# A change to a kernel

A Trainium2 kernel in raw Bass for eight cores. Each change is traced through the code before it is run; then its result is given, and at the end why.

## The inputs

From the reference program:

~~~python
kernel_name = 'mk_decoder_preln_d1_seqx_r4_3db0e2'
~~~

The reference program's inputs, by name, type and shape, before any split over the cores:

~~~text
x: float32 [8, 512, 512]
ctx_2048: float32 [8, 64, 512]
itok_BxS_0_1023: int32 [8, 512]
L0_attn_wq: float32 [512, 512]
L0_attn_wk: float32 [512, 256]
L0_attn_wv: float32 [512, 256]
L0_attn_wo: float32 [512, 512]
L0_xattn_W_kvc: float32 [512, 128]
L0_xattn_W_dq: float32 [512, 192]
L0_xattn_W_uq: float32 [192, 2048]
L0_xattn_W_qr: float32 [192, 1024]
L0_xattn_W_uk: float32 [128, 2048]
L0_xattn_W_kr: float32 [128, 64]
L0_xattn_W_uv: float32 [128, 2048]
L0_xattn_W_o: float32 [2048, 512]
L0_ffn_w_gate: float32 [2048, 512]
L0_ffn_w_up: float32 [2048, 512]
L0_ffn_w_down: float32 [512, 2048]
~~~

## The kernel

This version passes the check below. Parts that the changes do not touch are left out, as marked.

~~~python
from contextlib import ExitStack
import concourse.bass as bass
from concourse import mybir
P = 128
F32 = mybir.dt.float32
F32R = mybir.dt.float32r
BF16 = mybir.dt.bfloat16
F8 = mybir.dt.float8e4
I32 = mybir.dt.int32
ALU = mybir.AluOpType
ACT = mybir.ActivationFunctionType
AX = mybir.AxisListType
NCORES = 8
S, D = 512, 512
NT, KC = S // P, D // P
H, G, HD = 16, 8, 32
HP = H // 2
LK, KVC, QC, R = 64, 128, 192, 64
QH = QC // 2
F = 2048
FC, FG = F // P, F // 512
EPS = 1e-5
NEG = -1e30
MAGIC = 12582912.0
# ... lines 25 to 28 left out
STACKED = 6 * 16
MAX_JOBS = [(4 * (n // 8) + 2 * (n % 2), n % 8 // 2, 2 + 2 * (n % 3)) for n in range(32)]
BESIDE = [("values", 0, 0), ("values", 0, 1), ("values", 1, 0), ("values", 1, 1),
          ("keys", 0, 0, 0), ("keys", 0, 0, 1), ("keys", 0, 1, 0), ("keys", 0, 1, 1),
          ("keys", 1, 0, 0), ("keys", 1, 0, 1), ("keys", 1, 1, 0), ("keys", 1, 1, 1),
          ("vT", 0, 0), ("vT", 0, 1), ("vT", 1, 0), ("vT", 1, 1),
          ("values", 2, 0), ("values", 2, 1), ("values", 3, 0), ("values", 3, 1),
# ... lines 36 to 43 stand in the diff
FRONT_BANK = [7, 6, 0, 7]
GATE_BANK = [1, 3, 1, 3]
UP_BANK = [2, 4, 2, 4]
HIDDEN_BANK = [5, 6, 5, 6]
DOWN_T_BANK = [[0, 7], [0, 7], [1, 3], [2, 4]]
DOWN_BANK = [0, 0, 0, 7]
# ... lines 50 to 59 stand in the diff
xt_lo had2_ps hcopy pair low_half high_half hid_sum hid_diff f2sc f2round f2int
f2int_tail f2intT_ps f2intT f2intT_tail down_ps y dve_step pool_step
""".split()
def block_kernel(nc, x, seg, ctxT, wq, wk, wv, wo, wkvc, wdq, wuqT, wqr, wuk, wkr2, wkrs2, wuv, wox,
                 gateT, upT, downT, had, rope_self, rope_cross, krope, iota, ident, out):
    ctx = ExitStack()
    with ctx:
        base, end = 16512, 229344
        at_byte = [base]
        def room(size):
            start = at_byte[0]
            at_byte[0] += (size + 31) // 32 * 32
            assert at_byte[0] <= end, at_byte[0] - end
            return start
        def place(name, shape, dt, offset=None):
            size = {F32: 4, F32R: 4, I32: 4, BF16: 2, F8: 1}[dt]
            for n in shape[1:]:
                size *= n
            return nc.alloc_sbuf_tensor_at(name, shape, dt, offset=room(size) if offset is None else offset)
        A_W = room(16384)
        wq_sb = place("wq_sb", [P, KC, D], F32, A_W)
# ... lines 81 to 87 stand in the diff
        parts = place("parts", [P, 4, S], F32R, A_ROT + 8192)
        had_sb = place("had_sb", [P, KC, D], F32R, A_ROT)
        down_w = place("down_w", [P, FC, D], F8, A_ROT + 8192)
        A_ROPE = room(4096)
        rope_sb = place("rope_sb", [P, 2, S], F32, A_ROPE)
        wdq_sb = place("wdq_sb", [P, KC, QC], F32, A_ROPE)
        ident_f = place("ident_f", [P, P], F32)
        ident_b = place("ident_b", [P, P], BF16)
# ... lines 96 to 110 left out
        xmax = place("xmax", [P, NT, H], F32)
        xsum = place("xsum", [P, NT, H], F32)
        xrec = place("xrec", [P, NT, H], F32)
        fs = place("fs", [P, NT, 8], F32)
        f2s = place("f2s", [P, NT, 8], F32)
        gmax = place("gmax", [P, NT, FG], F32)
        wabs = place("wabs", [P, 3, 4], F32)
# ... lines 118 to 123 stand in the diff
        A_AK = room(8192)
        ak0 = place("ak0", [QH, H * LK], F32, A_AK)
        ak1 = place("ak1", [QH, H * LK], F32, A_AK + 4096)
        kd = place("kd", [P, 2, P], F32)
        A_ST = room(32768)
        wst = place("wst", [P, KC * F], F32, A_ST)
        gate_w = place("gate_w", [P, KC, F], F8)
# ... lines 131 to 134 left out
        vw = place("vw", [P, NT, G * HD], F32, A_V)
# ... lines 136 to 153 left out
        krope_sb = place("krope_sb", [P, 4, LK], F32, A_VP + 4096)
        ktmp = place("ktmp", [P, 4, LK], F32, A_VP + 5120)
        wuk_sb = place("wuk_sb", [P, H, P], F32, A_P)
        wuv_sb = place("wuv_sb", [P, H, P], F32, A_P + 8192)
        wox_sb = [place(f"wox_sb{n}", [P, 2, D], F32, at) for n, at in enumerate(
# ... lines 159 to 165 stand in the diff
        ptx = [place(f"ptx{n}", [P, HP, P], F32R, (A_Q + 24576, A_W + 12288)[n]) for n in range(2)]
        ptx_lo = [place(f"ptx_lo{n}", [P, HP, P], F32R, A_XT + 4096 * n) for n in range(2)]
        qc = [place(f"qc{m}", [QH, S], F32R, A_Q + 28672 + 2048 * m) for m in range(2)]
        qc_lo = [place(f"qc_lo{m}", [QH, S], F32R, A_V + 2048 * m) for m in range(2)]
        wqr_hi = [place(f"wqr_hi{m}", [QH, H * R], F32R, A_K + 4096 * m) for m in range(2)]
        wqr_lo = [place(f"wqr_lo{m}", [QH, H * R], F32R, A_W + 8192 + 4096 * m) for m in range(2)]
        ak_hi = [place(f"ak_hi{m}", [QH, H * LK], F32R, A_W + 4096 * m) for m in range(2)]
# ... lines 173 to 190 left out
        f2qT = place("f2qT", [P, FC, P], BF16, A_Q + 28672)
        ps = ctx.enter_context(nc.psum_tensor("ps", [P, 8, 512], F32))
        sems = {n: ctx.enter_context(nc.semaphore(n)) for n in SEMAPHORES}
# ... lines 194 to 199 left out
        def transposed_ready(t, half):
            if t < 2:
                return "f2intT", 2 * t + half + 1
            return ("f2intT_tail", t - 1) if half else ("f2intT", t + 3)
        def wait_for(engine, name, count):
            engine.wait_ge(sems[name], count)
        @block.sync
        def _(sp):
            def load(name, *pairs):
                for dst, src in pairs:
                    sp.dma_start(dst, src).then_inc(sems[name], 16)
            def load_ffn(n, quarters=range(4)):
# ... lines 212 to 219 stand in the diff
                load(f"in_wox{p}", (wox_sb[p][:, :, :],
                                    wox[2 * P * p:2 * P * (p + 1), :].rearrange("(u p) n -> p u n", p=P)))
            def stack(j, half, done):
                dst = ks[:, 4 * half:4 * half + 4, :] if j == 0 else qs[:, G * (j - 1) + 4 * half:G * (j - 1) + 4 * half + 4, :]
                src = slice(64 * half, 64 * half + 64)
                kinds = (0, 0, 1) if j == 0 else (0, 1, 0)
                for kind in range(2):
                    sp.wait_ge(sems["rope_l" if kind else "rope_h"], 2 * j + 2)
                    for c in range(3):
                        if kinds[c] != kind:
                            continue
                        for odd in range(2):
                            r0 = 32 * c + 16 * odd
                            sp.dma_start(dst[r0:r0 + 16, :, :].bitcast(F32),
                                         parts_of[j][src, 2 * kind + odd, :].bitcast(F32)).then_inc(sems[done], 16)
# ... lines 235 to 259 left out
            sp.wait_ge(sems["kT_ps"], 2)
            load_wox(0)
            load_wox(1)
            sp.wait_ge(sems["vT_ps"], 2)
            load_wox(2)
            load_wox(3)
            sp.wait_ge(sems["ak_ps"], 4)
            load_ffn(0, (0,))
            sp.wait_ge(sems["rope_m"], 12)
            load_wox(4)
            sp.wait_ge(sems["v_ps"], NT)
            load_wox(5)
            load_ffn(0, (1,))
            sp.wait_ge(sems["stack2a"], STACKED)
            sp.wait_ge(sems["stack2b"], STACKED)
            load_ffn(0, (2,))
            load_wox(6)
            load_wox(7)
            load_ffn(0, (3,))
# ... lines 279 to 292 stand in the diff
                sp.dma_start(out[t * P:(t + 1) * P, :], xcur[:, t, :]).then_inc(sems["store"], 16)
            sp.wait_ge(sems["store"], 16 * NT)
        @block.tensor
        def _(pe):
            reader = {}
            def take(*banks):
                need = {}
                for b in banks:
                    if b in reader:
                        name, k = reader[b]
                        need[name] = max(need.get(name, k), k)
                for name, k in need.items():
                    pe.wait_ge(sems[name], k)
            def transposes_of_xn(n, b):
                pe.wait_ge(sems["xn"], n + 1)
                take(b)
                for c in range(KC):
                    mm = pe.transpose(ps[:, b, c * P:(c + 1) * P], xn[:, n % 2, c * P:(c + 1) * P], ident_f[:, :])
                mm.then_inc(sems["xt_ps"], 1)
                reader[b] = ("xt", n + 1) if n < 8 else ("xt_lo", n - 7)
            def warm_up(count, b):
                take(b)
                for _ in range(count):
                    pe.matmul(ps[:, b, 0:P], ones[:, :], ones[:, :], start=True, stop=True)
            def project_keys(odd, half):
                pe.wait_ge(sems["xt"], 2 * half + 2)
                pe.wait_ge(sems["in_wk"], 16)
                q = slice(256 * half, 256 * half + 256)
                for c in range(KC):
                    mm = pe.matmul(ps[:, 2 + odd, q], wk_sb[:, c, odd * P:(odd + 1) * P], xT[:, c, q],
                                   start=c == 0, stop=c == KC - 1)
                if half:
                    mm.then_inc(sems["proj"], 1)
                    reader[2 + odd] = ("rope_m", 4)
            def project(j, odds=(0, 1)):
                pe.wait_ge(sems["xq_lo"], 2)
                pe.wait_ge(sems["wq_lo" if j == 1 else "wq_lo2"], 1)
                for odd in odds:
                    b = 2 + 2 * j + odd
                    take(b)
                    cols = slice((2 * j - 2 + odd) * P, (2 * j - 1 + odd) * P)
# ... lines 334 to 338 left out
            def latent_context():
                pe.wait_ge(sems["in_ctx"], 80)
                for c in range(KC):
                    mm = pe.matmul(ps[:, 7, 0:LK], wkvc_sb[:, c, :], ctxT_sb[:, c, :], start=c == 0, stop=c == KC - 1)
                mm.then_inc(sems["kv_ps"], 1)
                reader[7] = ("kv", 1)
            def rotary_keys():
                pe.wait_ge(sems["kv"], 1)
                for v in range(2):
                    mm = pe.matmul(ps[:, 1, v * LK:(v + 1) * LK], wkr_sb[:, v, :], kvT[:, :], start=True, stop=True)
                mm.then_inc(sems["kr_ps"], 1)
                reader[1] = ("kr", 1)
            def by_heads(w, name, half, b, heads=range(8)):
                if 0 in heads:
                    pe.wait_ge(sems["in_wuk" if name == "kT" else "in_wuv"], 16)
                    take(b)
                for u in heads:
                    mm = pe.matmul(ps[:, b, u * LK:(u + 1) * LK], w[:, 8 * half + u, :], kvT[:, :], start=True, stop=True)
                if 7 in heads:
                    mm.then_inc(sems[name + "_ps"], 1)
                    reader[b] = (name, half + 1)
            def keys_of_latent_queries(half, m, heads):
                lo, hi = ((0, QH), (QH, QC))[m]
                if heads == 0:
                    pe.wait_ge(sems[f"in_wuqT{half}"], 16)
                    pe.wait_ge(sems["kT"], half + 1)
# ... lines 365 to 372 left out
            def values_to_outputs(p, b):
                if p == 0:
                    pe.wait_ge(sems["vT"], 2)
                pe.wait_ge(sems[f"in_wox{p}"], 16)
                take(b)
                for u in range(2):
                    mm = pe.matmul(ps[64 * u:64 * u + 64, b, :], vT[:, 2 * p + u, :], wox_sb[p][:, u, :],
                                   start=True, stop=True, tile_position=(0, 64 * u))
                mm.then_inc(sems["vo_ps"], 1)
                reader[b] = ("vo", p + 1)
            def sum_weights(n):
                pe.wait_ge(sems["wabs"], 4 * n + 4)
                b = TOTAL_BANK[n]
                take(b)
                pe.matmul(ps[:, b, 0:4], ones[:, :], wabs[:, n, :], start=True, stop=True).then_inc(sems["wtot_ps"], 1)
                reader[b] = ("wtot", n + 1)
            def values(t, chunks=range(KC)):
                b = t % 2
                if 0 in chunks:
                    pe.wait_ge(sems["in_wv"], 16)
                    take(b)
                for c in chunks:
                    mm = pe.matmul(ps[:, b, 0:G * HD], xT[:, c, t * P:(t + 1) * P], wv_sb[:, c, :],
                                   start=c == 0, stop=c == KC - 1)
                if KC - 1 in chunks:
                    mm.then_inc(sems["v_ps"], 1)
                    reader[b] = ("vw", t + 1)
            def scores_for_max(n):
                h, t, b0 = MAX_JOBS[n]
                take(b0, b0 + 1)
                for u in range(2):
                    mm = pe.matmul(ps[:, b0 + u, :], qs[0:96, h + u, t * P:(t + 1) * P], ks[0:96, h // 2, :],
                                   start=True, stop=True)
                    reader[b0 + u] = ("smax", n + 1)
                mm.then_inc(sems["smax_ps"], 1)
            def maxima_to_rows(hg):
                pe.wait_ge(sems["nms"], hg + 1)
                take(0)
                for t in range(NT):
                    mm = pe.transpose(ps[0:H, 0, t * P:(t + 1) * P], negsplit[:, hg, t, :].bitcast(F32), ident_f[:, :])
                mm.then_inc(sems["nmt_ps"], 1)
                reader[0] = ("nmt", hg + 1)
            def scores(j):
                pair, kt, b0 = 2 * (j // 8) + j % 2, j % 8 // 2, 2 + 2 * (j % 2)
                take(b0, b0 + 1)
                for u in range(2):
                    mm = pe.matmul(ps[:, b0 + u, :], ks[0:98, pair, kt * P:(kt + 1) * P], qs[0:98, 2 * pair + u, :],
                                   start=True, stop=True)
                    reader[b0 + u] = ("probs", j + 1)
                mm.then_inc(sems["st_ps"], 1)
            def weigh(c, kt):
# ... lines 424 to 434 left out
            def denominators(c, part=0, parts=1):
# ... lines 436 to 440 left out
                for strip in range(4):
                    cols = slice(512 * (strip % 2), 512 * (strip % 2) + 512)
# ... lines 443 to 446 left out
                    mm.then_inc(sems["den"], 1)
                    reader[b] = ("at", c + 1)
            def project_out(t, chunks):
                take(t + 2)
                for c in chunks:
                    mm = pe.matmul(ps[:, t + 2, :], aT[:, c, t * P:(t + 1) * P], wo_sb[:, c, :],
                                   start=c == 0, stop=c == KC - 1)
                if KC - 1 in chunks:
                    mm.then_inc(sems["wo_ps"], 1)
                    reader[t + 2] = ("x1", t + 1)
                else:
                    reader.pop(t + 2, None)
            def latent_queries(half):
# ... lines 460 to 474 left out
            def rope_queries(half):
                pe.wait_ge(sems["qc"], 2 * half + 2)
                pe.wait_ge(sems["qc_lo"], 2 * half + 2)
                pe.wait_ge(sems["wqr_lo"], 2)
                for p in range(HP):
# ... lines 480 to 483 left out
                    cols = slice(p * P, (p + 1) * P)
# ... lines 485 to 489 left out
            def cross_scores(t):
# ... lines 491 to 493 left out
                for hb in range(2):
                    b = 4 + 2 * (t % 2) + hb
                    take(b)
                    cols = slice(512 * hb, 512 * hb + 512)
                    for k in range(2):
                        three_products(ps[:, b, :], qc[k][:, q], qc_lo[k][:, q], ak_hi[k][:, cols], ak_lo[k][:, cols], k == 0)
                    for u in range(4):
                        p = 4 * hb + u
                        pe.wait_ge(sems["xcs"], HP * (t // 2) + p + 1)
# ... lines 503 to 507 left out
            def cross_transposes(t):
                pe.wait_ge(sems["xprob"], t + 1)
                for hb in range(2):
                    take(hb)
                    for u in range(4):
                        p = 4 * hb + u
                        mm = pe.transpose(ps[:, hb, u * P:(u + 1) * P],
                                          ex[:, t % 2, 2 * p:2 * p + 2, :].rearrange("p h k -> p (h k)"), ident_f[:, :])
                    mm.then_inc(sems["pt_ps"], 1)
                    reader[hb] = ("ptx_lo", 2 * t + hb + 1)
            def cross_out(t, pairs=range(HP)):
                b = 2 + t % 2
                if 0 in pairs:
# ... lines 521 to 523 left out
                    pe.wait_ge(sems["vp_lo"], HP)
# ... lines 525 to 530 left out
            def ffn_rotate(t):
                b = FRONT_BANK[t]
                take(b)
                pe.wait_ge(sems["xt"], 8 + t + 1)
                for c in range(KC):
                    pe.matmul(ps[:, b, :], xT3[:, c, :], had_sb[:, c, :], start=c == 0, stop=False)
                    mm = pe.matmul(ps[:, b, :], xT3_lo[:, c, :], had_sb[:, c, :], start=False, stop=c == KC - 1)
                mm.then_inc(sems["had_ps"], 1)
                reader[b] = ("fround", t + 1)
            def ffn_integers(t):
# ... lines 541 to 550 left out
            def ffn_gate_up(t, groups):
                pe.wait_ge(sems["fintT"], t + 1)
                for g in groups:
                    for b, w, sem, user in ((GATE_BANK[g], gate_w, "gate_ps", "sg"), (UP_BANK[g], up_w, "up_ps", "hid")):
# ... lines 555 to 572 left out
            def ffn_down_transposes(t, halves):
                for half in halves:
                    b = DOWN_T_BANK[t][half]
                    take(b)
                    wait_for(pe, *integers_ready(t, half))
                    for c in range(8):
                        k = 8 * half + c
                        mm = pe.transpose(ps[:, b, :].bitcast(BF16)[:, c * P:(c + 1) * P],
                                          f2q[:, t % 2, k * P:(k + 1) * P], ident_b[:, :])
                    mm.then_inc(sems["f2intT_ps"], 1)
# ... lines 583 to 707 stand in the diff
                if 1 <= t <= NT:
                    ffn_hidden_rotate(t - 1, (2, 3))
                if t + 1 < NT:
                    ffn_integers(t + 1)
                if t + 2 < NT:
                    transposes_of_xn(8 + t + 2, FRONT_BANK[t + 2])
# ... lines 714 to 725 left out
        def _(act):
            def copy_out(name, k, to, b, cols=512):
                act.wait_ge(sems[name + "_ps"], k)
                act.copy(to, ps[0:to.shape[0], b, 0:cols]).then_inc(sems[name], 1)
            def evacuate_xt(n, b, to):
                act.wait_ge(sems["xt_ps"], n + 1)
                act.copy(to, ps[:, b, :].rearrange("p (c q) -> p c q", c=KC)).then_inc(sems["xt"], 1)
            def high_parts(j):
                for odd in range(2):
                    act.wait_ge(sems["rope_c"], 2 * j + odd + 1)
                    act.copy(parts_of[j][:, odd, :], rot[:, 2 * odd, :]).then_inc(sems["rope_h"], 1)
            def signs(n, quarter):
                act.wait_ge(sems[f"in_ffn{quarter}"], 16 * (n + 1))
                cols = slice(F * quarter, F * (quarter + 1))
# ... lines 740 to 749 stand in the diff
            def values(t):
                act.wait_ge(sems["v_ps"], t + 1)
                act.copy(vw[:, t, :], ps[:, t % 2, 0:G * HD]).then_inc(sems["vw"], 1)
            def maxima(hg):
                act.wait_ge(sems["nmt_ps"], hg + 1)
                if hg:
                    act.wait_ge(sems["rows_in"], 32)
                act.copy(rows[:, :], ps[0:H, 0, :]).then_inc(sems["nmt"], 1)
            def exponentials(j):
                act.wait_ge(sems["st_ps"], j + 1)
# ... lines 760 to 780 left out
            def ffn_round(t):
# ... lines 782 to 787 left out
                act.activation(fq[:, :], fv[:, :], ACT.Copy, bias=-MAGIC).then_inc(sems["fint"], 1)
# ... lines 789 to 810 left out
            def ffn_round2(t):
                act.wait_ge(sems["f2sc"], t + 1)
                for half in range(2):
                    if t > 2:
                        wait_for(act, *integers_ready(t - 1, half))
                    cols = slice(1024 * half, 1024 * half + 1024)
                    act.activation(fv2[:, cols], hy[t % 2][:, 8 * half:8 * half + 8, :].rearrange("p u q -> p (u q)"),
                                   ACT.Copy, bias=MAGIC, scale=f2s[:, t, 2:3]).then_inc(sems["f2round"], 1)
            def ffn_integers2(t):
                for half in range(2) if t < 2 else (1,):
                    cols = slice(1024 * half, 1024 * half + 1024)
# ... lines 822 to 824 left out
                    act.activation(f2q[:, t % 2, cols], fv2[:, cols], ACT.Copy, bias=-MAGIC).then_inc(sems["f2int"], 1)
            def ffn_int2T(t):
                for half in range(2) if t < 2 else (0,):
                    act.wait_ge(sems["f2intT_ps"], 2 * t + half + 1)
                    if t:
                        act.wait_ge(sems["down_ps"], t)
                    act.copy(f2qT[:, 8 * half:8 * half + 8, :].rearrange("p c q -> p (c q)"),
                             ps[:, DOWN_T_BANK[t][half], :].bitcast(BF16)).then_inc(sems["f2intT"], 1)
            act.wait_ge(sems["in_ident"], 16)
            act.copy(ident_b[:, :], ident_f[:, :]).then_inc(sems["ident_b"], 1)
            for t in range(NT):
# ... lines 836 to 838 left out
                act.copy(xq_hi[:, :, q], xT[:, :, q]).then_inc(sems["xq_hi"], 1)
            act.wait_ge(sems["in_wq"], 16)
            for half in range(2):
                cols = slice(256 * half, 256 * half + 256)
                act.copy(wq_hi[:, :, cols], wq_sb[:, :, cols]).then_inc(sems["wq_hi"], 1)
# ... lines 844 to 849 left out
            for n in range(32):
# ... lines 851 to 859 left out
                elif work == "outputs":
                    p = which[0]
                    if p == 0:
                        act.wait_ge(sems["kd"], 4)
                        act.wait_ge(sems["stack1a"], STACKED)
                        act.wait_ge(sems["stack1b"], STACKED)
                    copy_out("vo", p + 1, vp[:, p, :], p % 2)
# ... lines 867 to 889 stand in the diff
                for t in (2 * half, 2 * half + 1):
                    evacuate_xt(4 + t, 4 + t % 2, xT[:, :, t * P:(t + 1) * P])
                if half:
                    act.wait_ge(sems["wo_ps"], NT)
                    for m in range(2):
                        act.copy(ak_hi[m][:, :], (ak0, ak1)[m][:, :]).then_inc(sems["ak_hi"], 1)
                    signs_and_sums(1, 3)
                for m in range(2):
                    act.wait_ge(sems["dq_ps"], 2 * half + m + 1)
                    act.copy(qc[m][:, 256 * half:256 * half + 256], ps[0:QH, 6 + m, 0:256]).then_inc(sems["qc"], 1)
            for p in range(HP):
                act.copy(vp_hi[:, p, :], vp[:, p, :]).then_inc(sems["vp_hi"], 1)
            act.wait_ge(sems["den"], KC)
# ... lines 903 to 942 left out
        def _(dve):
            steps = [0]
            def step(ins):
                steps[0] += 1
                ins.then_inc(sems["dve_step"], 1)
# ... lines 948 to 959 left out
            def context_keys():
# ... lines 961 to 968 left out
                for v in range(2):
                    for u in range(2):
                        q = slice(64 * u, 64 * u + 64)
                        dve.tensor_tensor(kd[q, v, q], ktmp[q, 2 * v, :], ktmp[q, 2 * v + 1, :], ALU.add
                                          ).then_inc(sems["kd"], 1)
            def thresholds(n):
                dve.wait_ge(sems["wtot_ps"], n + 1)
                dve.tensor_reduce(wsum[:, n:n + 1], ps[:, TOTAL_BANK[n], 0:4], AX.X, ALU.add).then_inc(sems["wtot"], 1)
# ... lines 977 to 989 stand in the diff
                for v in (0, 2, 1, 3):
                    dve.wait_ge(sems["proj"], 2 * j + v % 2 + 1)
                    dve.tensor_tensor(rot[:, v, :], ps[:, 2 + 2 * j + v % 2, :], rope_sb[:, (v + v // 2) % 2, :],
                                      ALU.mult).then_inc(sems["rope_m"], 1)
            def combine(j):
                dve.wait_ge(sems["rope_m"], 4 * j + 4)
                dve.tensor_tensor(rot[:, 0, :], rot[:, 0, :], rot[:, 1, :], ALU.subtract).then_inc(sems["rope_c"], 1)
                dve.tensor_tensor(rot[:, 2, :], rot[:, 2, :], rot[:, 3, :], ALU.add).then_inc(sems["rope_c"], 1)
            def low_parts(j):
                to = parts_of[j]
                for odd in range(2):
                    dve.wait_ge(sems["rope_h"], 2 * j + odd + 1)
                    dve.tensor_tensor(to[:, 2 + odd, :], rot[:, 2 * odd, :], to[:, odd, :].bitcast(F32),
                                      ALU.subtract).then_inc(sems["rope_l"], 1)
# ... lines 1004 to 1015 left out
            def sum_probabilities(n):
                first, second = (pt[(4 * n + m) % 8][:, :] for m in (1, 3))
                total = psum[:, 1, :]
                if n % 2:
# ... lines 1020 to 1024 left out
                    dve.tensor_tensor(total, total, second, ALU.add).then_inc(sems["high_sum"], 1)
                    return
                dve.wait_ge(sems["probs"], 4 * n + 4)
                if n:
                    dve.wait_ge(sems["den"], n // 2)
                else:
                    dve.wait_ge(sems["stack0b"], STACKED)
                dve.tensor_tensor(total, first, second, ALU.add).then_inc(sems["high_sum"], 1)
            def copy_outputs(p):
                dve.wait_ge(sems["vo_ps"], p + 1)
                dve.tensor_copy(vp[:, p, :], ps[:, 1, :]).then_inc(sems["vo"], 1)
            def normalise_heads(c):
                dve.wait_ge(sems["pv"], 4 * c + 4)
                dve.wait_ge(sems["den"], c + 1)
                if c:
                    dve.wait_ge(sems["at"], c)
                b = WEIGHED[c]
                step(dve.reciprocal(rcp[:, :], ps[:, b + 1, :]))
                settle()
                dve.tensor_tensor(aT[:, c, :], ps[:, b, :], rcp[:, :], ALU.mult).then_inc(sems["at"], 1)
            def rotate_queries(half):
                if half:
                    dve.wait_ge(sems["sc_ps"], 2)
                else:
                    dve.wait_ge(sems["in_rope_x"], 16)
# ... lines 1050 to 1070 left out
            def mask_and_centre(t):
# ... lines 1072 to 1078 left out
                dve.tensor_tensor(e, ps[:, b0:b0 + 2, :].rearrange("p b (h k) -> p (b h) k", k=LK),
                                  maskt[:, t:t + 1, :].broadcast_to([P, H, LK]), ALU.add).then_inc(sems["masked"], 1)
# ... lines 1081 to 1085 left out
            def denominators(t):
                dve.wait_ge(sems["xexp"], t + 1)
                step(dve.tensor_reduce(xsum[:, t, :], ex[:, t % 2, :, :], AX.X, ALU.add))
                settle()
                dve.reciprocal(xrec[:, t, :], xsum[:, t, :]).then_inc(sems["xden"], 1)
# ... lines 1091 to 1126 left out
            def hidden(t, g):
# ... lines 1128 to 1132 left out
                dve.tensor_tensor(hid[t % 2][:, 4 * g:4 * g + 4, :].rearrange("p u q -> p (u q)"), sgate[:, n % 2, :],
                                  ps[:, UP_BANK[g], :], ALU.mult).then_inc(sems["hid"], 1)
            def pair(t, half):
# ... lines 1136 to 1140 left out
                dve.tensor_tensor(a, a, bank, ALU.add).then_inc(sems["pair"], 1)
# ... lines 1142 to 1185 left out
            def ffn_int2T(t):
                dve.wait_ge(sems["f2intT_ps"], 2 * t + 2)
                dve.wait_ge(sems["down_ps"], t)
                dve.tensor_copy(f2qT[:, 8:16, :].rearrange("p c q -> p (c q)"), ps[:, DOWN_T_BANK[t][1], :].bitcast(BF16)
                                ).then_inc(sems["f2intT_tail"], 1)
            def ffn_out(t):
                dve.wait_ge(sems["down_ps"], t + 1)
                dve.scalar_tensor_tensor(xcur[:, t, :], ps[:, DOWN_BANK[t], :], f2s[:, t, 5:6], xcur[:, t, :],
                                         ALU.mult, ALU.add).then_inc(sems["y"], 1)
# ... lines 1195 to 1214 left out
            low_parts(1)
            context_keys()
            rotate(2)
            combine(2)
            low_parts(2)
            for n in range(32):
                maximum(n)
# ... lines 1222 to 1239 stand in the diff
                dve.wait_ge(sems["x1"], t + 1)
                ln_stats(4 + t, xcur[:, t, :])
# ... lines 1242 to 1248 stand in the diff
            thresholds(1)
            for quarter in range(2):
                ternary(1, quarter)
            mask_and_centre(0)
            ternary(1, 2)
# ... lines 1254 to 1326 left out
        def _(pool):
            steps = [0]
            def step(ins):
                steps[0] += 1
                ins.then_inc(sems["pool_step"], 1)
            def settle():
                pool.wait_ge(sems["pool_step"], steps[0])
            def rsqrt(n):
                pool.wait_ge(sems["mv"], n + 1)
                step(pool.tensor_scalar(vare[:, n:n + 1], mv[:, n, 1:2], EPS, None, ALU.add))
                settle()
# ... lines 1338 to 1343 stand in the diff
            pool.wait_ge(sems["wq_hi"], 2)
            pool.tensor_tensor(wq_lo[:, :, 256:512], wq_sb[:, :, 256:512], wq_hi[:, :, 256:512].bitcast(F32), ALU.subtract
                               ).then_inc(sems["wq_lo2"], 1)
            pool.wait_ge(sems["in_seg"], 16)
            pool.wait_ge(sems["in_iota"], 16)
            step(pool.tensor_copy(seg_f[:, :], seg_i[:, :]))
# ... lines 1350 to 1362 left out
            pool.memset(ks[96:98, :, :].bitcast(F32), 1.0).then_inc(sems["ks_ones"], 1)
            pool.wait_ge(sems["ks_ones"], 1)
            def sum_probabilities(n):
                first, second = (pt[(4 * n + m) % 8][:, :] for m in (0, 2))
                total = psum[:, 0, :]
                if n % 2:
# ... lines 1369 to 1373 left out
                    pool.tensor_tensor(total, total, second, ALU.add).then_inc(sems["low_sum"], 1)
                    return
                pool.wait_ge(sems["probs"], 4 * n + 3)
                if n:
                    pool.wait_ge(sems["den"], n // 2)
                else:
                    pool.wait_ge(sems["stack0b"], STACKED)
                pool.tensor_tensor(total, first, second, ALU.add).then_inc(sems["low_sum"], 1)
            def rows_of_maxima(hg):
                pool.wait_ge(sems["nmt"], hg + 1)
                for part in range(2):
                    pool.dma_start(qs[96 + part:97 + part, 8 * hg:8 * hg + 8, :].bitcast(F32),
                                   rows[8 * part:8 * part + 8, :].bitcast(F32)).then_inc(sems["rows_in"], 16)
            rows_of_maxima(0)
            for n in range(2 * KC - 1):
                sum_probabilities(n)
                if n == 0:
                    rows_of_maxima(1)
                if n == 4:
                    pool.wait_ge(sems["vo_ps"], HP)
                    pool.dma_start(had_sb[:, :, :], had.rearrange("(c p) n -> p c n", p=P)).then_inc(sems["in_had"], 16)
# ... lines 1395 to 1404 stand in the diff
                low_parts(m, ak_lo[m][:, :], (ak0, ak1)[m][:, :], ak_hi[m][:, :], "ak")
            for p in range(HP):
                low_parts(p, vp_lo[:, p, :], vp[:, p, :], vp_hi[:, p, :], "vp")
            def normalise(t):
# ... lines 1409 to 1491 left out
~~~

## The check

Each version is built for the chip and then run in the instruction-level simulator with its race detector on. The run must end, and the outputs must be finite and agree with the reference within bounds. A version can fail by a data race, a semaphore race, a deadlock, NaN or inf, wrong values, a read of memory that it has not written, or a refusal by the build. The simulator fills memory that was never written with NaN and refuses most reads of bytes that still belong to an earlier tile.

## Change 1, to the kernel above

~~~diff
--- before.py
+++ after.py
@@ -36,8 +36,8 @@
           ("warm", 0), ("none",), ("outputs", 0), ("warm", 1), ("outputs", 1), ("warm", 0), ("warm", 0),
           ("outputs", 2), ("warm", 1), ("outputs", 3), ("warm", 0), ("warm", 0)]
 OUTPUTS_AT = [2, 6, 10, 14]
-SIGNS_AT = [3, 7, 11]
-SUMS_AT = [5, 9, 13]
+SUMS_AT = [3, 7, 11]
+SIGNS_AT = [21, 24, 28]
 MAXIMA_AT = 2
 WEIGHED = [6, 0, 6, 0]
 TOTAL_BANK = [7, 0, 5]
@@ -50,10 +50,10 @@
 SEMAPHORES = """
 x_in0 x_in1 x_in2 x_in3 in_ident in_ctx in_wk in_wq in_wv in_rope in_wuk in_wuqT0 in_wuqT1 in_wuv in_wox0 in_wox1 in_wox2 in_wox3
 in_wox4 in_wox5 in_wox6 in_wox7
-in_iota in_seg in_wo in_wdq in_wqr in_rope_x in_had in_ffn0 in_ffn1 in_ffn2 in_ffn3 stack0a stack0b stack1a stack1b stack2a stack2b rows_in store
+in_iota in_seg in_wo in_wdq in_wqr0 in_wqr1 in_rope_x in_had in_ffn0 in_ffn1 in_ffn2 in_ffn3 stack0a stack0b stack1a stack1b stack2a stack2b rows_in store
 const_ones xq_hi xq_lo wq_hi wq_lo wq_lo2 kd_zero ident_b mv rstd xn xt_ps xt proj v_ps vw rope_m rope_c rope_h rope_l
 kv_ps kv kr_ps kr kd kT_ps kT vT_ps vT ak_ps ak vo_ps vo
-signs wabs wtot_ps wtot ternary
+signs magic wabs wtot_ps wtot scaled gated ternary
 smax_ps smax nms nmt_ps nmt st_ps probs low_sum high_sum pv den at wo_ps x1
 dq_ps qc qc_lo wqr_hi wqr_lo ak_hi ak_lo vp_hi vp_lo xr_ps xcs sc_ps masked centred xexp xden xprob pt_ps ptx ptx_lo xo_ps x2 maskt ks_ones
 had_ps fsc gdiag fround fint fintT_ps fintT gate_ps up_ps sg silu hid
@@ -81,7 +81,6 @@
         wk_sb = place("wk_sb", [P, KC, G * HD], F32, A_W + 8192)
         wv_sb = place("wv_sb", [P, KC, G * HD], F32, A_W + 12288)
         wo_sb = place("wo_sb", [P, KC, D], F32, A_W)
-        wqr0 = place("wqr0", [QH, H * R], F32, A_W + 8192)
         wqr1 = place("wqr1", [QH, H * R], F32, A_W + 12288)
         A_ROT = room(16384)
         rot = place("rot", [P, 4, S], F32, A_ROT)
@@ -118,6 +117,7 @@
         wsum = place("wsum", [P, 3], F32)
         wsc = place("wsc", [P, 3], F32)
         wthr = place("wthr", [P, 3], F32)
+        unmagic = place("unmagic", [P, 1], F32)
         kvT = place("kvT", [P, LK], F32)
         A_Q, A_K, A_V, A_P, A_XT, A_XN = (room(n) for n in (32768, 16384, 4096, 16384, 8192, 4096))
         A_VP = room(16384)
@@ -159,7 +159,9 @@
             (A_P, A_P + 4096, A_P + 8192, A_P + 12288, A_ROPE, A_XT + 4096, A_ROT, A_ROT + 4096))]
         wuqT_sb = place("wuqT_sb", [P, H, QC], F32, A_ST)
         kT = place("kT", [P, H, LK], F32, A_ST + 12288)
-        vT = place("vT", [P, H, LK], F32)
+        A_VT = room(4096)
+        vT = place("vT", [P, H, LK], F32, A_VT)
+        wqr0 = place("wqr0", [QH, H * R], F32, A_VT)
         xc = place("xc", [P, HP, 256], F32, A_Q)
         xs = place("xs", [P, HP, 256], F32, A_Q + 8192)
         ex = place("ex", [P, 2, H, LK], F32, A_Q + 16384)
@@ -212,8 +214,10 @@
                 w = (gateT, upT, downT)[n].rearrange("(c p) n -> p c n", p=P)
                 to = wst[:, :].rearrange("p (c n) -> p c n", n=w.shape[2])
                 for quarter in quarters:
-                    if n:
-                        sp.wait_ge(sems["ternary"], 4 * n + quarter - 3)
+                    if n == 1:
+                        sp.wait_ge(sems["gated"], quarter + 1)
+                    elif n == 2:
+                        sp.wait_ge(sems["ternary"], quarter + 1)
                     c = slice(w.shape[1] // 4 * quarter, w.shape[1] // 4 * (quarter + 1))
                     load(f"in_ffn{quarter}", (to[:, c, :], w[:, c, :]))
             def load_wox(p):
@@ -279,14 +283,15 @@
             load("in_wo", (wo_sb[:, :, :], wo.rearrange("(c p) n -> p c n", p=P)))
             sp.wait_ge(sems["vo_ps"], 5)
             load("in_wdq", (wdq_sb[:, :, :].rearrange("p c n -> p (c n)"), wdq))
-            load_ffn(1, (0, 1))
+            sp.wait_ge(sems["vo_ps"], HP)
+            load("in_wqr0", (wqr0[:, :], wqr[0:QH, :]))
+            load_ffn(1, (0, 1, 2))
             sp.wait_ge(sems["pv"], 4 * KC)
             sp.wait_ge(sems["den"], KC)
-            load("in_wqr", (wqr0[:, :], wqr[0:QH, :]), (wqr1[:, :], wqr[QH:QC, :]))
-            load_ffn(1, (2,))
+            load("in_wqr1", (wqr1[:, :], wqr[QH:QC, :]))
+            load_ffn(1, (3,))
             sp.wait_ge(sems["st_ps"], 2 * H)
             load("in_rope_x", (ropex_sb[:, :, :], rope_cross))
-            load_ffn(1, (3,))
             load_ffn(2)
             for t in range(NT):
                 sp.wait_ge(sems["y"], t + 1)
@@ -583,125 +588,7 @@
                     reader[b] = transposed_ready(t, half)
             def ffn_down(t):
                 if t == 0:
-                    pe.wait_ge(sems["ternary"], 12)
-                take(DOWN_BANK[t])
-                for half in range(2):
-                    wait_for(pe, *transposed_ready(t, half))
-                    for c in range(8):
-                        k = 8 * half + c
-                        mm = pe.matmul(ps[:, DOWN_BANK[t], :], f2qT[:, k, :], down_w[:, k, :], start=k == 0, stop=k == FC - 1)
-                mm.then_inc(sems["down_ps"], 1)
-                reader[DOWN_BANK[t]] = ("y", t + 1)
-            pe.wait_ge(sems["const_ones"], 1)
-            warm_up(12, 7)
-            pe.wait_ge(sems["in_ident"], 16)
-            for t in range(NT):
-                transposes_of_xn(t, t % 2)
-                if t < 2:
-                    warm_up(2, 7)
-                if t == 2:
-                    project_keys(0, 0)
-            project_keys(1, 0)
-            for odd in range(2):
-                project_keys(odd, 1)
-            project(1)
-            latent_context()
-            project(2, (0,))
-            rotary_keys()
-            project(2, (1,))
-            for half in range(2):
-                by_heads(wuk_sb, "kT", half, half)
-            pe.wait_ge(sems["stack0a"], STACKED)
-            pe.wait_ge(sems["stack1a"], STACKED)
-            for n in range(32):
-                if n == 8:
-                    pe.wait_ge(sems["stack1b"], STACKED)
-                if n == 16:
-                    pe.wait_ge(sems["stack0b"], STACKED)
-                    pe.wait_ge(sems["stack2a"], STACKED)
-                if n == 24:
-                    pe.wait_ge(sems["stack2b"], STACKED)
-                scores_for_max(n)
-                work, *which = BESIDE[n]
-                if work == "keys":
-                    keys_of_latent_queries(*which)
-                elif work == "values":
-                    values(which[0], range(2 * which[1], 2 * which[1] + 2))
-                elif work == "vT":
-                    by_heads(wuv_sb, "vT", which[0], which[0], range(4 * which[1], 4 * which[1] + 4))
-                elif work == "outputs":
-                    values_to_outputs(which[0], which[0] % 2)
-                elif work == "warm":
-                    warm_up(1, which[0])
-                if n == 21:
-                    maxima_to_rows(0)
-            pe.wait_ge(sems["rows_in"], 32)
-            pe.wait_ge(sems["ks_ones"], 1)
-            pe.wait_ge(sems["vw"], 4)
-            scores(0)
-            scores(1)
-            for j in range(0, 2 * H, 2):
-                if j + 2 == H:
-                    pe.wait_ge(sems["rows_in"], 64)
-                if j + 2 < 2 * H:
-                    scores(j + 2)
-                    scores(j + 3)
-                if j == MAXIMA_AT:
-                    maxima_to_rows(1)
-                weigh(j // 8, j % 8 // 2)
-                if j and j % 8 == 0:
-                    denominators(j // 8 - 1)
-                if j in OUTPUTS_AT:
-                    values_to_outputs(4 + OUTPUTS_AT.index(j), 1)
-                if j == 16:
-                    sum_weights(0)
-                if j >= 2 * H - 4:
-                    if j == 2 * H - 4:
-                        denominators(KC - 1, 0, 3)
-                    denominators(KC - 1, (j - 2 * H + 6) // 2, 3)
-            pe.wait_ge(sems["in_wo"], 16)
-            pe.wait_ge(sems["at"], KC - 1)
-            for t in range(2):
-                project_out(t, range(KC - 1))
-            pe.wait_ge(sems["at"], KC)
-            for t in range(2):
-                project_out(t, (KC - 1,))
-            for t in range(2, NT):
-                project_out(t, range(KC))
-            transposes_of_xn(4, 4)
-            transposes_of_xn(5, 5)
-            pe.wait_ge(sems["in_wdq"], 16)
-            latent_queries(0)
-            transposes_of_xn(6, 4)
-            transposes_of_xn(7, 5)
-            pe.wait_ge(sems["in_wqr"], 32)
-            rope_queries(0)
-            latent_queries(1)
-            sum_weights(1)
-            pe.wait_ge(sems["kd"], 4)
-            cross_scores(0)
-            cross_scores(1)
-            rope_queries(1)
-            cross_scores(2)
-            cross_transposes(0)
-            cross_scores(3)
-            cross_transposes(1)
-            cross_out(0)
-            cross_out(1)
-            cross_transposes(2)
-            sum_weights(2)
-            cross_transposes(3)
-            transposes_of_xn(8, FRONT_BANK[0])
-            cross_out(2)
-            pe.wait_ge(sems["in_had"], 16)
-            ffn_rotate(0)
-            transposes_of_xn(9, FRONT_BANK[1])
-            cross_out(3, range(4))
-            pe.wait_ge(sems["ident_b"], 1)
-            ffn_integers(0)
-            ffn_rotate(1)
-            cross_out(3, range(4, HP))
-            pe.wait_ge(sems["ternary"], 8)
+                    pe.wait_ge(sems["ternary"], 8)
             for t in range(NT + 2):
                 if t < NT:
                     ffn_gate_up(t, (0, 1))
@@ -740,10 +627,24 @@
                 w = ternary_w[n][:, :, :].rearrange("p c n -> p (c n)")[:, cols]
                 act.activation(w, wst[:, cols], ACT.Sign, saturate=False).then_inc(sems["signs"], 1)
             def sums(n, quarter):
-                act.wait_ge(sems["signs"], 4 * n + quarter + 1)
+                act.wait_ge(sems["signs"], 4 * n + quarter - 3)
                 cols = slice(F * quarter, F * (quarter + 1))
                 act.activation(wst[:, cols], wst[:, cols], ACT.Abs, accum_out=wabs[:, n, quarter:quarter + 1]
                                ).then_inc(sems["wabs"], 1)
+            def magnitudes(quarter):
+                act.wait_ge(sems[f"in_ffn{quarter}"], 16)
+                cols = slice(F * quarter, F * (quarter + 1))
+                w = gate_w[:, :, :].rearrange("p c n -> p (c n)")[:, cols]
+                act.activation(w, wst[:, cols], ACT.Abs, saturate=False, accum_out=wabs[:, 0, quarter:quarter + 1]
+                               ).then_inc(sems["wabs"], 1)
+            def rounded_signs(quarter):
+                act.wait_ge(sems["scaled"], quarter + 1)
+                if quarter == 0:
+                    act.wait_ge(sems["magic"], 1)
+                    act.wait_ge(sems["wabs"], 4)
+                cols = slice(F * quarter, F * (quarter + 1))
+                w = gate_w[:, :, :].rearrange("p c n -> p (c n)")[:, cols]
+                act.activation(w, wst[:, cols], ACT.Sign, bias=unmagic[:, :], saturate=False).then_inc(sems["gated"], 1)
             def signs_and_sums(n, quarter):
                 signs(n, quarter)
                 sums(n, quarter)
@@ -867,23 +768,24 @@
                 if n == 21:
                     maxima(0)
                 elif n == 30:
-                    signs(0, 0)
-                elif n == 31:
-                    sums(0, 0)
+                    magnitudes(0)
             for j in range(2 * H):
                 exponentials(j)
                 if j == MAXIMA_AT + 3:
                     maxima(1)
-                if j in SIGNS_AT:
-                    signs(0, 1 + SIGNS_AT.index(j))
-                elif j in SUMS_AT:
-                    sums(0, 1 + SUMS_AT.index(j))
+                if j in SUMS_AT:
+                    magnitudes(1 + SUMS_AT.index(j))
+                elif j in SIGNS_AT:
+                    rounded_signs(SIGNS_AT.index(j))
+            act.wait_ge(sems["st_ps"], 2 * H)
+            act.wait_ge(sems["in_wqr0"], 16)
+            act.copy(wqr_hi[0][:, :], wqr0[:, :]).then_inc(sems["wqr_hi"], 1)
+            rounded_signs(3)
             act.wait_ge(sems["pv"], 4 * KC)
             act.wait_ge(sems["den"], KC)
             signs_and_sums(1, 0)
-            act.wait_ge(sems["in_wqr"], 32)
-            for m in range(2):
-                act.copy(wqr_hi[m][:, :], (wqr0, wqr1)[m][:, :]).then_inc(sems["wqr_hi"], 1)
+            act.wait_ge(sems["in_wqr1"], 16)
+            act.copy(wqr_hi[1][:, :], wqr1[:, :]).then_inc(sems["wqr_hi"], 1)
             signs_and_sums(1, 1)
             signs_and_sums(1, 2)
             for half in range(2):
@@ -977,13 +879,20 @@
                 dve.wait_ge(sems["wtot"], n + 1)
                 step(dve.tensor_scalar(wsc[:, n:n + 1], wsum[:, n:n + 1], 1.0 / (F * D), EPS, ALU.mult, ALU.max))
                 settle()
-                step(dve.tensor_scalar(wthr[:, n:n + 1], wsc[:, n:n + 1], 0.5, None, ALU.mult))
+                if n:
+                    step(dve.tensor_scalar(wthr[:, n:n + 1], wsc[:, n:n + 1], 0.5, None, ALU.mult))
+                else:
+                    step(dve.reciprocal(wthr[:, 0:1], wsc[:, 0:1]))
                 settle()
             def ternary(n, quarter):
                 cols = slice(F * quarter, F * (quarter + 1))
                 w = ternary_w[n][:, :, :].rearrange("p c n -> p (c n)")[:, cols]
                 dve.scalar_tensor_tensor(w, wst[:, cols], wthr[:, n:n + 1], w, ALU.is_gt, ALU.mult, saturate=False
                                          ).then_inc(sems["ternary"], 1)
+            def scaled(quarter):
+                cols = slice(F * quarter, F * (quarter + 1))
+                dve.tensor_scalar(wst[:, cols], wst[:, cols], wthr[:, 0:1], MAGIC, ALU.mult, ALU.add
+                                  ).then_inc(sems["scaled"], 1)
             def rotate(j):
                 if j:
                     dve.wait_ge(sems["rope_l"], 2 * j)
@@ -1222,18 +1131,17 @@
                 if n % 16 == 15:
                     split_maxima(n // 16)
             for n in range(2 * KC - 1):
+                if n and n % 2 == 0:
+                    normalise_heads(n // 2 - 1)
                 if n == 4:
                     thresholds(0)
-                    ternary(0, 0)
+                    scaled(0)
                 sum_probabilities(n)
                 if n < 4:
                     copy_outputs(4 + n)
-                elif n == 5:
-                    ternary(0, 1)
-                if n and n % 2 == 0:
-                    normalise_heads(n // 2 - 1)
+                else:
+                    scaled(n - 3)
             normalise_heads(KC - 1)
-            ternary(0, 2)
             for t in range(NT):
                 dve.wait_ge(sems["wo_ps"], t + 1)
                 dve.tensor_tensor(xcur[:, t, :], ps[:, t + 2, :], xcur[:, t, :], ALU.add).then_inc(sems["x1"], 1)
@@ -1242,7 +1150,6 @@
                 if t:
                     ln_normalise(4 + t - 1, xcur[:, t - 1, :])
             ln_normalise(7, xcur[:, 3, :])
-            ternary(0, 3)
             latent_low(0)
             rotate_queries(0)
             latent_low(1)
@@ -1338,6 +1245,7 @@
                 pool.tensor_tensor(rstd[:, n:n + 1], vare[:, n:n + 1], mhalf[:, :], ALU.pow).then_inc(sems["rstd"], 1)
             pool.memset(ones[:, :], 1.0).then_inc(sems["const_ones"], 1)
             step(pool.memset(mhalf[:, :], -0.5))
+            pool.memset(unmagic[:, :], -MAGIC).then_inc(sems["magic"], 1)
             pool.memset(kd[:, :, :], 0.0).then_inc(sems["kd_zero"], 1)
             for t in range(NT):
                 rsqrt(t)
@@ -1395,10 +1303,11 @@
             def low_parts(n, to, whole, hi, name):
                 pool.wait_ge(sems[name + "_hi"], n + 1)
                 pool.tensor_tensor(to, whole, hi.bitcast(F32), ALU.subtract).then_inc(sems[name + "_lo"], 1)
+            pool.wait_ge(sems["den"], KC)
+            low_parts(0, wqr_lo[0][:, :], wqr0[:, :], wqr_hi[0][:, :], "wqr")
             rsqrt(4)
             rsqrt(5)
-            for m in range(2):
-                low_parts(m, wqr_lo[m][:, :], (wqr0, wqr1)[m][:, :], wqr_hi[m][:, :], "wqr")
+            low_parts(1, wqr_lo[1][:, :], wqr1[:, :], wqr_hi[1][:, :], "wqr")
             rsqrt(6)
             rsqrt(7)
             for m in range(2):
~~~

### Trace

1. The hunks, in order.
- Tables: `SUMS_AT = [3, 7, 11]`, `SIGNS_AT = [21, 24, 28]`.
- Semaphores: `in_wqr` becomes `in_wqr0` and `in_wqr1`; `magic`, `scaled`, `gated` are new.
- SBUF: `wqr0` moves from `A_W + 8192` to `A_VT`, shared with `vT`; `unmagic` [P, 1] is new.
- SP: `load_ffn` waits on `gated` for n = 1 and on `ternary` for n = 2; the `wqr` loads are split and reordered.
- PE: 125 lines become 7. `ffn_down` keeps its head, with a `ternary` wait of 8, and everything up to `for t in range(NT + 2):` goes.
- ACT: `sums` threshold altered; `magnitudes` and `rounded_signs` added; the `wqr_hi` copies split.
- DVE: `thresholds(0)` takes a reciprocal; `scaled` added; `ternary(0, ...)` removed; `normalise_heads` moved ahead of the sums.
- Pool: memset of `unmagic`; `low_parts(0, ... "wqr")` placed after a wait on `den`.

2. Space. `unmagic` has 4 bytes per partition, rounded up by `room` to 32. `vT` was already 16 * 64 * 4 = 4096 bytes with its own room, and `wqr0` is H * R * 4 = 16 * 64 * 4 = 4096 bytes on 96 partitions. The growth is 32 bytes.

3. Does `wqr0` overwrite `vT` while the PE still reads it? The load comes after `sp.wait_ge(sems["vo_ps"], HP)`, that is 8. Each `values_to_outputs(p, ...)` adds one through `mm.then_inc(sems["vo_ps"], 1)`, and the Trainium skill on TensorE says matmuls complete in program order. The value 8 means that all eight pairs have read `vT`. That wait closes the overlap, provided that the PE reaches those calls.

4. Gate quantisation. `magnitudes(q)` waits for `in_ffn{q}` at 16, writes |w| to `gate_w` and increments `wabs`; four calls give 4. `scaled(q)` rewrites `wst` as w / scale + MAGIC. `rounded_signs(q)` waits `scaled` q + 1 and writes Sign(x - MAGIC). On DVE `scaled` runs as `scaled(0)` at n = 4, then `scaled(n - 3)` for n = 4, 5, 6, which are quarters 1, 2, 3. All four quarters are covered. Could `scaled` overtake `magnitudes` reading `wst`? `thresholds(0)` waits for `wtot_ps` 1, which is produced by `sum_weights(0)` after `pe.wait_ge(sems["wabs"], 4)`. The order rests on a PE instruction.

5. Counts. `signs` is no longer raised for n = 0, so for n = 1, quarter 0, `4 * n + quarter - 3` is 1 and for n = 2, quarter 3, it is 8. `ternary` likewise has 4 increments for n = 1 and 4 for n = 2, which matches the new 8 in `ffn_down`. `load_ffn(1)` quarter 3 waits `gated` 4, given by `rounded_signs(3)`, which waits for `scaled` 4. The numbers agree.

6. The PE hunk in detail. After `def ffn_down(t):` and `if t == 0:` the new body is `pe.wait_ge(sems["ternary"], 8)` alone. The next line is the context line `for t in range(NT + 2):` at the indentation of the tensor function itself. Is the removed part perhaps re-added further on? The header is `-583,125 +588,7`, a net loss of 118 lines. The following hunk is `-740 +627`, an offset of -113, which equals +5 - 118. No printed hunk between them puts anything back, and the offset leaves no room for one. The deletion is real.

7. What left with it. The rest of `ffn_down`: `take`, the waits on the transposed halves, the 16 matmuls into `DOWN_BANK[t]`, the increment of `down_ps` and the `reader` entry. The whole PE programme before the FFN loop also left: the waits on `const_ones`, `in_ident`, `stack0a` to `stack2b`, `rows_in`, `ks_ones`, `vw`, `in_wo`, `at`, `in_wdq`, `in_wqr`, `kd`, `in_had`, `ident_b` and `ternary`. With them went every call of `transposes_of_xn` for n = 0 to 9, `project_keys`, `latent_context`, `scores`, `weigh`, `project_out`, `cross_scores`, `cross_out`, `sum_weights`, `ffn_rotate(0)`, `ffn_rotate(1)` and `ffn_integers(0)`.

8. The PE now, first trip. `reader` is empty. The first call is `ffn_gate_up(0, (0, 1))`, whose first line is `pe.wait_ge(sems["fintT"], t + 1)`, a wait for 1. Who can raise `fintT`? The raising line is in a left-out part. Whichever engine holds it, could it run without the PE? On ACT, the programme after `ident_b` enters `for t in range(NT)`; lines 836 to 838 are not shown, but `ffn_round` and what follows stand far behind. ACT must first pass, on printed lines, `act.wait_ge(sems["st_ps"], 2 * H)`, then `pv` at `4 * KC` and `den` at `KC`. `st_ps` and `den` are raised on printed PE instructions only (`scores` and `denominators`), and neither is called any more.

9. DVE. `copy_outputs(4)` at n = 0 waits for `vo_ps` 5, and `normalise_heads(0)` waits for `pv` 4 and `den` 1. Before that, `rotate` waits for `proj`, raised by PE projections. DVE therefore stops ahead of any FFN work. Pool has `rows_of_maxima(0)`, which waits for `nmt` 1, raised by ACT after `nmt_ps`, a PE transpose that no longer happens. SP waits for `kT_ps` 2.

10. Does the loop supply its own first value later? Within it stands `ffn_integers(t + 1)`, tile 1 at the earliest and behind the blocked wait. In-order issue on the PE keeps it from being reached. The cycle is: PE waits for `fintT`, and every other engine waits for a PE product.

11. Could something else fail earlier, for example a race? The PE issues no matmul at all before its stop, and the printed waits of the other engines are kept or replaced as in steps 3 to 5. They run only until their first wait on a PE semaphore. Unused helper functions are legal Python, and no printed line still names `in_wqr`. No build refusal shows in the new operands: the bias is a [P, 1] SBUF operand on ACT, and the memset is to SBUF on Pool.

12. Weighing. The gate requantisation hangs together; the deleted PE programme does not. Even past the first wait, `down_ps` is never raised, so `ffn_out` and the `y` waits before the stores would block too. Both faults are certain on every schedule, and the `fintT` wait is met first. The forecast is that the engines stop with the PE at `fintT` >= 1 and the others waiting for PE results: a deadlock.

Verdict before the run: it deadlocks (chance of passing: 2 in 100).

### Result

The version deadlocked.

~~~text
DeadlockException: Deadlock detected!
simulate(): machine quiescent with 54 timeline(s) still parked — deadlock:
  core 0 I-1091: parked on SemWait { wait: SyncWait { sync_type: semaphore, id: 153, ant_name: Some("xt_ps"), wait_mode: sem_ge_imm, wait_value: Some(1), wait_reg: None }, receive_overhead_ns: 8 }
  core 0 I-1568: parked on SemWait { wait: SyncWait { sync_type: semaphore, id: 153, ant_name: Some("xt_ps"), wait_mode: sem_ge_imm, wait_value: Some(1), wait_reg: None }, receive_overhead_ns: 7 }
[cut]
~~~

## Why change 1 failed

Another version passed the same check. Against the failing version:

~~~diff
--- before.py
+++ after.py
@@ -589,6 +589,125 @@
             def ffn_down(t):
                 if t == 0:
                     pe.wait_ge(sems["ternary"], 8)
+                take(DOWN_BANK[t])
+                for half in range(2):
+                    wait_for(pe, *transposed_ready(t, half))
+                    for c in range(8):
+                        k = 8 * half + c
+                        mm = pe.matmul(ps[:, DOWN_BANK[t], :], f2qT[:, k, :], down_w[:, k, :], start=k == 0, stop=k == FC - 1)
+                mm.then_inc(sems["down_ps"], 1)
+                reader[DOWN_BANK[t]] = ("y", t + 1)
+            pe.wait_ge(sems["const_ones"], 1)
+            warm_up(12, 7)
+            pe.wait_ge(sems["in_ident"], 16)
+            for t in range(NT):
+                transposes_of_xn(t, t % 2)
+                if t < 2:
+                    warm_up(2, 7)
+                if t == 2:
+                    project_keys(0, 0)
+            project_keys(1, 0)
+            for odd in range(2):
+                project_keys(odd, 1)
+            project(1)
+            latent_context()
+            project(2, (0,))
+            rotary_keys()
+            project(2, (1,))
+            for half in range(2):
+                by_heads(wuk_sb, "kT", half, half)
+            warm_up(10, 6)
+            pe.wait_ge(sems["stack0a"], STACKED)
+            pe.wait_ge(sems["stack1a"], STACKED)
+            for n in range(32):
+                if n == 8:
+                    pe.wait_ge(sems["stack1b"], STACKED)
+                if n == 16:
+                    pe.wait_ge(sems["stack0b"], STACKED)
+                    pe.wait_ge(sems["stack2a"], STACKED)
+                if n == 24:
+                    pe.wait_ge(sems["stack2b"], STACKED)
+                scores_for_max(n)
+                work, *which = BESIDE[n]
+                if work == "keys":
+                    keys_of_latent_queries(*which)
+                elif work == "values":
+                    values(which[0], range(2 * which[1], 2 * which[1] + 2))
+                elif work == "vT":
+                    by_heads(wuv_sb, "vT", which[0], which[0], range(4 * which[1], 4 * which[1] + 4))
+                elif work == "outputs":
+                    values_to_outputs(which[0], which[0] % 2)
+                elif work == "warm":
+                    warm_up(1, which[0])
+                if n == 21:
+                    maxima_to_rows(0)
+            pe.wait_ge(sems["rows_in"], 32)
+            pe.wait_ge(sems["ks_ones"], 1)
+            pe.wait_ge(sems["vw"], 4)
+            scores(0)
+            scores(1)
+            for j in range(0, 2 * H, 2):
+                if j + 2 == H:
+                    pe.wait_ge(sems["rows_in"], 64)
+                if j + 2 < 2 * H:
+                    scores(j + 2)
+                    scores(j + 3)
+                if j == MAXIMA_AT:
+                    maxima_to_rows(1)
+                weigh(j // 8, j % 8 // 2)
+                if j and j % 8 == 0:
+                    denominators(j // 8 - 1)
+                if j in OUTPUTS_AT:
+                    values_to_outputs(4 + OUTPUTS_AT.index(j), 1)
+                if j == 16:
+                    sum_weights(0)
+                if j >= 2 * H - 4:
+                    if j == 2 * H - 4:
+                        denominators(KC - 1, 0, 3)
+                    denominators(KC - 1, (j - 2 * H + 6) // 2, 3)
+            pe.wait_ge(sems["in_wo"], 16)
+            pe.wait_ge(sems["at"], KC - 1)
+            for t in range(2):
+                project_out(t, range(KC - 1))
+            pe.wait_ge(sems["at"], KC)
+            for t in range(2):
+                project_out(t, (KC - 1,))
+            for t in range(2, NT):
+                project_out(t, range(KC))
+            transposes_of_xn(4, 4)
+            transposes_of_xn(5, 5)
+            pe.wait_ge(sems["in_wdq"], 16)
+            latent_queries(0)
+            transposes_of_xn(6, 4)
+            transposes_of_xn(7, 5)
+            rope_queries(0)
+            latent_queries(1)
+            sum_weights(1)
+            pe.wait_ge(sems["kd"], 4)
+            cross_scores(0)
+            cross_scores(1)
+            rope_queries(1)
+            cross_scores(2)
+            cross_transposes(0)
+            cross_scores(3)
+            cross_transposes(1)
+            cross_out(0)
+            cross_out(1)
+            cross_transposes(2)
+            sum_weights(2)
+            cross_transposes(3)
+            transposes_of_xn(8, FRONT_BANK[0])
+            cross_out(2)
+            pe.wait_ge(sems["in_had"], 16)
+            ffn_rotate(0)
+            transposes_of_xn(9, FRONT_BANK[1])
+            cross_out(3, range(4))
+            pe.wait_ge(sems["ident_b"], 1)
+            ffn_integers(0)
+            ffn_rotate(1)
+            cross_out(3, range(4, HP))
+            pe.wait_ge(sems["gated"], 4)
+            pe.wait_ge(sems["ternary"], 4)
             for t in range(NT + 2):
                 if t < NT:
                     ffn_gate_up(t, (0, 1))
~~~

In the failing version the body of `ffn_down` ends after `pe.wait_ge(sems["ternary"], 8)`, and the next PE line is `for t in range(NT + 2):`. The whole PE programme between them is gone, including every call of `transposes_of_xn` outside that loop. Its `mm.then_inc(sems["xt_ps"], 1)` is the increment that the parked instructions need: `evacuate_xt` on ACT waits with `act.wait_ge(sems["xt_ps"], n + 1)`, which is 1 for n = 0. The message shows I-1091 and I-1568 parked on `xt_ps` at 1. It does not name their engines; the first is likely an ACT copy of the first transposed tile.

PE itself begins with `ffn_gate_up(0, (0, 1))`, which waits for `fintT` at 1. That value depends on results of the missing programme. The calls of `transposes_of_xn` left in the loop sit behind this wait, so neither side moves.

The repair's single hunk restores the body of `ffn_down` and the PE programme, whose first transposes are `transposes_of_xn(t, t % 2)`, after the wait on `const_ones`, a warm-up and the wait on `in_ident`. It supplies the missing increments, so it is a cure. It also waits on `gated` 4 and `ternary` 4 before the loop. The deciding rule comes from the code and the message: a wait needs an increment that is reached. A chip would hang too (not run), as the skill lists unsatisfiable semaphore waits among the causes of hangs.

The trace in hindsight. The forecast was right. Step 6 decided it: the header arithmetic 125 to 7 lines, net -118, and the offset +5 - 118 = -113 show a real deletion; steps 7 to 10 turn it into the blocked PE. Steps 8 to 10 left the `fintT` producer open, since its line is left out, and argued that no engine could reach it; the message confirms only the waits on `xt_ps` at 1, the early end of the same stall. The second fault, `down_ps` never raised, is absent from the passing version, which restores `mm.then_inc(sems["down_ps"], 1)`. The passing version keeps the wait of `ternary` 8 in `ffn_down`, consistent with the count in step 5.

To carry over. When a hunk shrinks one engine's programme sharply, use the hunk headers to confirm that nothing is put back, then list each semaphore that the removed calls raised and look for a wait on it that remains.
